# A change to a kernel

A Trainium2 kernel in Tile for eight cores. Each change is traced through the code before it is run; then its result is given, and at the end why.

## The inputs

From the reference program:

~~~python
kernel_name = 'mk_seq_postln_d1_jaxref_r8_343fdb'
_drawn_inputs = setup_float32
def setup_float32(seed: int=0):
    np.random.seed(seed)
    _w = jnp.asarray
    def _L0_attn_setup():
        import jax, jax.numpy as jnp
        import numpy as np
        NUM_HEADS = 16
        HIDDEN = 128
        HEAD_DIM = HIDDEN // NUM_HEADS
        B, L = (2, 256)
        key = jax.random.key(0)
        ks = jax.random.split(key, 5)
        scale = 1.0 / np.sqrt(HIDDEN)
        return {'x': jax.random.normal(ks[0], (B, L, HIDDEN), dtype=jnp.float32), 'Wq': jax.random.normal(ks[1], (HIDDEN, HIDDEN), dtype=jnp.float32) * scale, 'Wk': jax.random.normal(ks[2], (HIDDEN, HIDDEN), dtype=jnp.float32) * scale, 'Wv': jax.random.normal(ks[3], (HIDDEN, HIDDEN), dtype=jnp.float32) * scale, 'Wo': jax.random.normal(ks[4], (HIDDEN, HIDDEN), dtype=jnp.float32) * scale}
    _L0_attn_in = _L0_attn_setup()
    def _L0_ffn_setup():
        import jax, jax.numpy as jnp
        import numpy as np
        B, L, D = (2, 128, 128)
        HID, E, K = (256, 8, 2)
        key = jax.random.key(0)
        ks = jax.random.split(key, 4)
        std = 0.02
        return {'x': jax.random.normal(ks[0], (B, L, D), dtype=jnp.float32), 'router_scale': jnp.ones((D,), dtype=jnp.float32), 'router_w': jax.random.normal(ks[1], (D, E), dtype=jnp.float32) * std, 'gating_w': jax.random.normal(ks[2], (E, 2, HID, D), dtype=jnp.float32) * std, 'linear_w': jax.random.normal(ks[3], (E, HID, D), dtype=jnp.float32) * std, 'per_expert_scale': jnp.ones((E,), dtype=jnp.float32)}
    _L0_ffn_in = _L0_ffn_setup()
    _d = {'L0_attn_x': _L0_attn_in['x'], 'L0_attn_Wq': _L0_attn_in['Wq'], 'L0_attn_Wk': _L0_attn_in['Wk'], 'L0_attn_Wv': _L0_attn_in['Wv'], 'L0_attn_Wo': _L0_attn_in['Wo'], 'L0_ffn_router_scale': _L0_ffn_in['router_scale'], 'L0_ffn_router_w': _L0_ffn_in['router_w'], 'L0_ffn_gating_w': _L0_ffn_in['gating_w'], 'L0_ffn_linear_w': _L0_ffn_in['linear_w'], 'L0_ffn_per_expert_scale': _L0_ffn_in['per_expert_scale']}
    _x0 = _d['L0_attn_x']
    _d['L0_attn_x'] = jax.random.normal(jax.random.fold_in(jax.random.key(0), 1), (1, 2048, 128), dtype=_x0.dtype)
    del _x0
    return _d
def setup_float32(seed=0):
    import zlib
    import numpy as np
    out = dict(_drawn_inputs(seed))
    spreads = {'L0_ffn_router_scale': (1.0, 0.6), 'L0_ffn_per_expert_scale': (1.0, 0.6)}
    factors = {'L0_attn_Wq': 3.459,
     'L0_ffn_router_w': 8.0,
     'L0_ffn_gating_w': 8.0,
     'L0_ffn_linear_w': 8.0}
    for name, (base, spread) in spreads.items():
        noise = np.random.default_rng([zlib.crc32(name.encode()), seed]).standard_normal(out[name].shape)
        drawn = base * np.exp(spread * noise) if base else spread * noise
        out[name] = jnp.asarray(drawn.astype(out[name].dtype))
    for name, factor in factors.items():
        out[name] = (out[name] * factor).astype(out[name].dtype)
    return out
def setup_inputs():
    return {k: jnp.asarray(v).astype(jnp.bfloat16) for k, v in setup_float32(0).items()}
~~~

## The kernel

This version passes the check below.

~~~python
from contextlib import ExitStack
import numpy as np
import ml_dtypes
import concourse.bass as bass
import concourse.tile as tile
from concourse import mybir
from concourse.libnrt import (
    PhysicalAddress,
    get_dma_mask_from_physical,
    logical_to_physical_core_id,
)
BF = mybir.dt.bfloat16
F32 = mybir.dt.float32
F16 = mybir.dt.float16
SCALE = 0.125
ALU = mybir.AluOpType
ACT = mybir.ActivationFunctionType
N = 8
P = 128
E = 8
def input_shard_spec():
    return {"L0_attn_x": (None, ("core_a", "core_b", "hbm"), None)}
def chip_plan(arm):
    node = arm.node_id_4 & 1
    base = arm.logical - arm.logical % N
    me = arm.logical % N
    phys = [logical_to_physical_core_id(base + r, node, trn_type="TRN2") for r in range(N)]
    assert phys[me] % 8 == arm.pa.pnc
    return me, phys
def dst_of(ap, phys, sem):
    pa = PhysicalAddress.from_phys(phys)
    return bass.Dst(ap, rid=pa.rid, pnc=pa.pnc, write_sem=sem)
def bits(mask, n, taken):
    out = 0
    for e in range(16):
        if n and (mask >> e) & 1 and not (taken >> e) & 1:
            out |= 1 << e
            n -= 1
    assert n == 0
    return out
def spread_masks(me, phys):
    taken, masks = 0, {}
    far = [r for r in range(N) if get_dma_mask_from_physical(phys[me], phys[r]) != 0xFFFF]
    for r in far + [r for r in range(N) if r not in far]:
        m = bits(get_dma_mask_from_physical(phys[me], phys[r]), 2, taken)
        taken |= m
        masks[r] = m
    return masks
def const_table():
    i = np.arange(P)
    causal = (i[:, None] % 64 <= np.arange(64)[None, :]).astype(np.float32)
    block = (i[:, None] // 8 == np.arange(16)[None, :]).astype(np.float32)
    block = np.repeat(block[:, :, None], 9, axis=2).reshape(P, 144)
    hm = ((i[:, None] // 8) % 4 == np.arange(4)[None, :]).astype(np.float32)
    iota = np.tile(np.arange(8)[None, :], (P, 2)).astype(np.float32)
    pad = np.zeros((P, 28), np.float32)
    return np.concatenate([causal, block, hm, iota, pad], axis=1).astype(ml_dtypes.bfloat16)
def kernel(tc, ins, outs):
    body(tc, ins, outs)
def body(tc, ins, outs):
    nc = tc.nc
    x = ins["L0_attn_x"][0]
    out = outs[0][0]
    v, s, g, pe = nc.vector, nc.scalar, nc.gpsimd, nc.tensor
    eng = mybir.EngineType
    order = ExitStack()
    order.enter_context(tc.manual_schedule(engines={eng.PE, eng.Pool, eng.SP, eng.DVE, eng.Activation}))
    with (
        tc.tile_pool(name="sb", bufs=1) as sb,
        tc.tile_pool(name="wk", bufs=3) as wk,
        tc.tile_pool(name="pA", bufs=4, space=bass.MemoryType.PSUM) as pA,
        tc.tile_pool(name="pB", bufs=2, space=bass.MemoryType.PSUM) as pB,
        tc.tile_pool(name="pY", bufs=2, space=bass.MemoryType.PSUM) as pY,
    ):
        def bank(name, pool=pA):
            return pool.tile([P, 512], F32, tag="t", name=name)
        def bankh(name, pool=pB, dt=BF):
            return pool.tile([P, 1024], dt, tag="t", name=name)
        cst_d = nc.inline_tensor(const_table(), name="cst")
        cst = sb.tile([P, 256], BF, name="cst")
        xr = sb.tile([P, 2, P], BF, name="xr")
        wst = sb.tile([P, 4, P], BF, name="wst")
        gw = sb.tile([P, E, 2, 2, P], BF, name="gw")
        lw = sb.tile([P, E, 2, P], BF, name="lw")
        rw = sb.tile([P, E], BF, name="rw")
        rs = sb.tile([P, 1], BF, name="rs")
        pes = sb.tile([P, E], BF, name="pes")
        gsrc = ins["L0_ffn_gating_w"][:].rearrange("e t (p c) d -> p (e t) (c d)", c=2)
        lsrc = ins["L0_ffn_linear_w"][:].rearrange("e (p c) d -> p e (c d)", c=2)
        nc.sync.dma_start(out=xr[:].rearrange("p i d -> p (i d)"), in_=x.rearrange("(p i) d -> p (i d)", i=2))
        nc.sync.dma_start(out=wst[:, 0, :], in_=ins["L0_attn_Wk"][:, :])
        nc.sync.dma_start(out=wst[:, 2, :], in_=ins["L0_attn_Wv"][:, :])
        nc.sync.dma_start(out=wst[:, 1, :], in_=ins["L0_attn_Wq"][:, :])
        nc.sync.dma_start(out=cst[:], in_=cst_d[:, :])
        nc.sync.dma_start(out=wst[:, 3, :], in_=ins["L0_attn_Wo"][:, :])
        def load_gating(q):
            return nc.sync.dma_start(
                out=gw[:, 2 * q : 2 * q + 2].rearrange("p e t c d -> p (e t) (c d)"), in_=gsrc[:, 4 * q : 4 * q + 4]
            )
        def load_linear():
            return nc.sync.dma_start(out=lw[:].rearrange("p e c d -> p e (c d)"), in_=lsrc)
        def behind(load, ins):
            tc.add_manual_dep(
                load.ins, ins.ins.name, mybir.DependencyInfo(mybir.DependencyClass.Sync, mybir.DependencyReason.DATA),
                reason="the exchange goes ahead of other transfers",
            )
        load_gating(0)
        load_gating(1)
        nc.sync.dma_start(out=rw[:], in_=ins["L0_ffn_router_w"][:, :])
        nc.sync.dma_start(out=rs[:], in_=ins["L0_ffn_router_scale"][:].unsqueeze(1))
        nc.sync.dma_start(out=pes[:], in_=ins["L0_ffn_per_expert_scale"][:].unsqueeze(0).to_broadcast([P, E]))
        load_gating(2)
        load_gating(3)
        causal, block, hmask = cst[:, 0:64], cst[:, 64:208], cst[:, 208:212]
        iota = cst[:, 212:228].rearrange("p (k e) -> p k e", k=2)
        ident = sb.tile([P, P], BF, name="ident")
        ident16 = sb.tile([P, P], F16, name="ident16")
        cenb = sb.tile([P, P], BF, name="cenb")
        cen = sb.tile([P, P], F32, name="cen")
        slots = sb.tile([P, N, 9], F32, name="slots")
        every = sb.tile([64, 2, N, 256], BF, name="every")
        zero = sb.tile([2, 32], F16, name="zero")
        junk = sb.tile([2, N, 32], F16, name="junk")
        ones = sb.tile([1, P], BF, name="ones")
        zrow = sb.tile([P, 144], BF, name="zrow")
        one3 = sb.tile([P, P], BF, name="one3")
        epsc = sb.tile([P, 1], BF, name="epsc")
        parts, left = [], float(np.sqrt(np.float64(1e-5) * P))
        for _ in range(3):
            parts.append(float(np.asarray(left, ml_dtypes.bfloat16)))
            left -= parts[-1]
        onec = sb.tile([1, 256], BF, name="onec")
        vext = sb.tile([P, 2, 16, 9], F16, name="vext")
        stats = sb.tile([P, 9], F32, name="stats")
        nhalf = sb.tile([P, 2], F32, name="nhalf")
        HUGE = 2.0**127
        needle = sb.tile([P, 2, 8], F32, name="needle")
        neg1 = sb.tile([P, 1], F32, name="neg1")
        g.memset(ident[:], 1.0)
        g.affine_select(ident[:], ident[:], [[-1, P]], ALU.is_equal, 0.0, base=0, channel_multiplier=1)
        g.memset(slots[:], 0.0)
        g.memset(zero[:], 0.0)
        v.memset(onec[:], SCALE)
        v.memset(ones[:], 1.0)
        v.memset(zrow[:], 0.0)
        v.memset(every[:, 0].rearrange("p a d -> p (a d)").bitcast(F32), 0.0)
        g.memset(every[:, 1].rearrange("p a d -> p (a d)").bitcast(F32), 0.0)
        stack = ExitStack()
        cc = stack.enter_context(tc.collective(replica_groups=[list(range(N))], shared_outs=[slots[:], every[:], junk[:]], sems=4))
        v.memset(neg1[:], float(np.log(SCALE) - 1.0))
        v.tensor_copy(ident16[:], ident[:])
        v.tensor_scalar(cen[:], ident[:], -1.0 / P, None, op0=ALU.add)
        v.tensor_copy(cenb[:], cen[:])
        v.tensor_scalar(cen[:], cen[:], ((1.0 + 1e-6) * P) ** -0.5, None, op0=ALU.mult)
        v.memset(one3[:], 1.0)
        g.memset(vext[:, :, :, 8:9], 1.0)
        g.memset(nhalf[:], -0.5)
        g.memset(needle[:], HUGE)
        g.memset(stats[:, 6:8], 0.0)
        g.memset(stats[:, 8:9], 1e-5 * P)
        g.memset(epsc[:], 0.0)
        for k in range(3):
            g.affine_select(epsc[:], epsc[:], [[0, 1]], ALU.not_equal, parts[k], base=-k, channel_multiplier=1)
        xT = sb.tile([P, 256], BF, name="xT")
        xTp = sb.tile([P, 2, P], BF, name="xTp")
        wT = sb.tile([P, 3, P], BF, name="wT")
        woT = sb.tile([P, P], F16, name="woT")
        pk = bank("pk")
        pv = bank("pv")
        pq = bank("pq")
        warm = bank("warm")
        def keep_warm(n):
            for _ in range(n):
                pe.matmul(warm[:, 0:128], lhsT=ident[:], rhs=ident[:], start=True, stop=True)
        pe.matmul(pk[:, 0:256], lhsT=ones[:], rhs=onec[:], start=True, stop=False)
        pe.matmul(pq[:, 0:256], lhsT=ones[:], rhs=onec[:], start=True, stop=False)
        keep_warm(11)
        pt = bankh("pt")
        pwk, pwv, pwq = bankh("pwk", pY), bankh("pwv", pY), bankh("pwq")
        for i in range(2):
            pe.transpose(pt[:, i * 128 : i * 128 + 128], xr[:, i, :], ident[:])
        v.tensor_copy(xT[:].rearrange("d (p i) -> d i p", i=2), pt[:, 0:256].rearrange("d (i p) -> d i p", i=2))
        keep_warm(1)
        pe.transpose(pwk[:, 0:128], wst[:, 0, :], ident[:])
        s.mul(wT[:, 0, :], pwk[:, 0:128], SCALE)
        pe.transpose(pwv[:, 0:128], wst[:, 2, :], ident[:])
        v.tensor_copy(wT[:, 2, :], pwv[:, 0:128])
        keep_warm(3)
        for i in range(2):
            pe.matmul(pk[:, i * 128 : i * 128 + 128], lhsT=xT[:, i * 128 : i * 128 + 128], rhs=wT[:, 0, :], start=False, stop=(i == 1))
        ek = wk.tile([P, 256], F32, name="ek")
        s.activation(ek[:], pk[:, 0:256], ACT.Exp, bias=neg1[:], scale=1.0 / SCALE)
        pe.transpose(pwq[:, 0:128], wst[:, 1, :], ident[:])
        v.tensor_scalar(wT[:, 1, :], pwq[:, 0:128], SCALE, None, op0=ALU.mult)
        for i in range(2):
            pe.matmul(pv[:, i * 128 : i * 128 + 128], lhsT=xT[:, i * 128 : i * 128 + 128], rhs=wT[:, 2, :], start=True, stop=True)
        v.tensor_copy(vext[:, :, :, 0:8], pv[:, 0:256].rearrange("p (i h e) -> p i h e", i=2, e=8))
        phk = sb.tile([P, 2, P], F16, name="phk")
        v.scalar_tensor_tensor(phk[:].rearrange("p i d -> p (i d)"), ek[:], SCALE, pk[:, 0:256], op0=ALU.min, op1=ALU.max)
        keep_warm(2)
        pe.matmul(pq[:, 0:256], lhsT=wT[:, 1, :], rhs=xT[:], start=False, stop=True)
        pe.matmul(warm[:, 256:384], lhsT=wst[:, 3, :], rhs=cenb[:], start=True, stop=True)
        keep_warm(3)
        pst = bank("pst", pB)
        ve = vext[:].rearrange("p i h e -> p i (h e)")
        for i in range(2):
            pe.matmul(pst[:, 0:144], lhsT=phk[:, i, :], rhs=ve[:, i], start=(i == 0), stop=(i == 1))
        own = wk.tile([P, 16, 9], F32, name="own")
        mine = sb.tile([P, 9], F32, name="mine")
        eq = wk.tile([P, 256], F32, name="eq")
        s.activation(eq[:], pq[:, 0:256], ACT.Exp, bias=neg1[:], scale=1.0 / SCALE)
        qT = sb.tile([P, 256], F16, name="qT")
        v.scalar_tensor_tensor(qT[:], eq[:], SCALE, pq[:, 0:256], op0=ALU.min, op1=ALU.max)
        v.tensor_tensor(own[:].rearrange("p h e -> p (h e)"), pst[:, 0:144], block, op=ALU.mult)
        qx = sb.tile([P, 4, 256], F16, name="qx")
        def spread_q(j):
            v.tensor_scalar(qx[:, j, 0:128], qT[:, 0:128], hmask[:, j : j + 1], None, op0=ALU.mult)
        spread_q(0)
        g.tensor_tensor(qx[:, 3, 0:128], qT[:, 0:128], hmask[:, 3:4].to_broadcast([P, P]), op=ALU.mult)
        made_mine = v.tensor_reduce(mine[:], own[:].rearrange("p h e -> p e h"), mybir.AxisListType.X, ALU.add)
        behind(load_linear(), made_mine)
        spread_q(1)
        spread_q(2)
        rwf = sb.tile([P, E], F32, name="rwf")
        g.tensor_tensor(rwf[:], rw[:], rs[:].to_broadcast([P, E]), op=ALU.mult)
        for arm in tc.SwitchCoreId([mybir.EngineType.Pool], n=256):
            me, phys = chip_plan(arm)
            masks = spread_masks(me, phys)
            tr = []
            for r in range(N):
                m = masks[r]
                if r > me:
                    tr.append(bass.RemoteDMATransfer(dma_engine_mask=m, srcs=[mine[:]], dsts=[dst_of(slots[:, me, :], phys[r], cc.sems[0].sem)]))
                else:
                    tr.append(bass.RemoteDMATransfer(dma_engine_mask=m, srcs=[zero[:]], dsts=[dst_of(junk[:, me, :], phys[r], cc.sems[0].sem)]))
            cc.remote_dma_fused(tr)
        pkT = bankh("pkT", pA, dt=F16)
        for i in range(2):
            pe.transpose(pkT[:, i * 128 : i * 128 + 128], phk[:, i, :], ident16[:])
        kT = sb.tile([P, 256], F16, name="kT")
        s.copy(kT[:], pkT[:, 0:256])
        s.copy(woT[:], warm[:, 256:384])
        g.tensor_tensor(
            qx[:, :, 128:256], qT[:, 128:256].unsqueeze(1).to_broadcast([P, 4, P]),
            hmask.unsqueeze(2).to_broadcast([P, 4, P]), op=ALU.mult,
        )
        pre = sb.tile([P, 3, 144], F16, name="pre")
        pss = bank("pss", pB)
        raw = sb.tile([P, 288], F16, name="raw")
        def sum_states():
            for c, (i, n) in enumerate(((0, 64), (0, 128), (1, 64))):
                pe.matmul(pss[:, c * 144 : c * 144 + 144], lhsT=phk[0:n, i, :], rhs=ve[0:n, i], start=True, stop=True)
        def pre_states(e, lo, n):
            e.tensor_tensor(
                pre[:, lo : lo + n], pss[:, lo * 144 : (lo + n) * 144].rearrange("p (c f) -> p c f", c=n),
                block.unsqueeze(1).to_broadcast([P, n, 144]), op=ALU.mult,
            )
        class T:
            pass
        tl = [T(), T()]
        def pre_rest():
            s.copy(raw[:], pss[:, 144:432])
            g.tensor_tensor(
                pre[:, 1:3], raw[:].rearrange("p (c f) -> p c f", c=2), block.unsqueeze(1).to_broadcast([P, 2, 144]), op=ALU.mult
            )
        gT = sb.tile([P, E, 2, 2, P], BF, name="gT")
        pg = [None] * 4
        def turn_gating(k, lo=0, hi=8):
            if lo == 0:
                pg[k] = bankh("pg", pY)
            for c in range(lo, hi):
                e = 2 * k + c // 4
                pe.transpose(pg[k][:, c * 128 : c * 128 + 128], gw[:, e, c % 4 // 2, c % 2, :], ident[:])
        def copy_gating(k):
            s.copy(gT[:, 2 * k : 2 * k + 2].rearrange("p e t c h -> p (e t c h)"), pg[k][:])
        def load_gelu():
            tiny = sb.tile([1, 1], F32, name="tiny")
            s.activation(tiny[:], gT[0:1, 3, 1, 1, 127:128], ACT.Gelu_apprx_tanh)
        rh = sb.tile([P, 2, E], BF, name="rh")
        wa = sb.tile([P, 2, E], BF, name="wa")
        pesh = sb.tile([P, E], F32, name="pesh")
        def router_weights():
            tl[0].pr = pr = bank("pr", pB)
            pe.matmul(pr[:, 0:8], lhsT=cen[:], rhs=rwf[:], start=True, stop=True)
        def split(dst, lo, k):
            pr = tl[0].pr[:, lo : lo + 8]
            if k == 0:
                v.tensor_copy(dst[:, 0, :], pr)
            else:
                v.tensor_tensor(dst[:, 1, :], pr, dst[:, 0, :], op=ALU.subtract)
        def router_weights2():
            pr = tl[0].pr
            for k in range(2):
                pe.matmul(pr[:, 16:24], lhsT=wst[:, 3, :], rhs=rh[:, k, :], start=(k == 0), stop=(k == 1))
        sm = sb.tile([P, 2, 16, 64], F16, name="sm")
        x1T = sb.tile([P, 2, P], F16, name="x1T")
        x1c = sb.tile([P, 2, E, P], F16, name="x1c")
        comb = sb.tile([P, 2, E], F16, name="comb")
        ps = {}
        wy = []
        def warm_y(n):
            if not wy:
                wy.append(bank("warm_y", pY))
            while n > 0:
                w = min(n, 4)
                pe.matmul(wy[0][:, 0 : w * 128], lhsT=ident[:], rhs=wst[:, 0:w, :].rearrange("p k d -> p (k d)"), start=True, stop=True)
                n -= w
        def scores(i, q):
            p_ = ps[i, q] = bank("psc")
            for ch in range(2):
                t0 = i * 128 + ch * 64
                pe.matmul(
                    p_[64 * ch : 64 * ch + 64, 0:256],
                    lhsT=kT[32 * q : 32 * q + 32, t0 : t0 + 64], rhs=qx[32 * q : 32 * q + 32, :, t0 : t0 + 64],
                    start=True, stop=True, tile_position=(32 * q, 64 * ch),
                )
        def mask(i, q, e=v):
            p_ = ps[i, q]
            e.tensor_tensor(
                sm[:, i, 4 * q : 4 * q + 4, :], p_[:, 0:256].rearrange("p (j t) -> p j t", j=4),
                causal.unsqueeze(1).to_broadcast([P, 4, 64]), op=ALU.mult,
            )
        def before(i):
            t = tl[i]
            t.po = bank("po")
            if i == 1:
                pe.matmul(t.po[:, 0:144], lhsT=qT[:, 128:256], rhs=pre[:, 1, :], start=True, stop=False)
            else:
                pe.matmul(t.po[:, 0:144], lhsT=ident[:], rhs=zrow[:], start=True, stop=False)
            pe.matmul(
                t.po[64:128, 0:144], lhsT=qT[:, i * 128 + 64 : i * 128 + 128], rhs=pre[:, 2 * i, :],
                start=False, stop=False, tile_position=(0, 64),
            )
        def ahead(i):
            pe.matmul(tl[i].po[:, 0:144], lhsT=qT[:, i * 128 : i * 128 + 128], rhs=ext[:], start=False, stop=True)
        def local(i, lo=0, hi=16):
            t = tl[i]
            for h in range(lo, hi):
                for ch in range(2):
                    a = 64 * ch
                    pe.matmul(
                        t.po[a : a + 64, h * 9 : h * 9 + 9], lhsT=sm[a : a + 64, i, h, :], rhs=vext[a : a + 64, i, h, :],
                        start=False, stop=False, tile_position=(a, a),
                    )
        def recip(i):
            t = tl[i]
            t.rec = wk.tile([P, 16], F32, name="rec")
            v.reciprocal(t.rec[:].unsqueeze(2), t.po[:, 0:144].rearrange("p (h e) -> p h e", e=9)[:, :, 8:9])
        def divide(i):
            t = tl[i]
            po3 = t.po[:, 0:144].rearrange("p (h e) -> p h e", e=9)
            t.o = wk.tile([P, P], F16, name="o_")
            v.scalar_tensor_tensor(
                t.o[:].rearrange("p (h e) -> p h e", e=8), t.rec[:].unsqueeze(2).to_broadcast([P, 16, 8]), 1e6 / (SCALE * SCALE),
                po3[:, :, 0:8], op0=ALU.min, op1=ALU.mult,
            )
        def turn(i):
            t = tl[i]
            t.poT = bankh("poT", (pB, pY)[i], dt=F16)
            pe.transpose(t.poT[:, 0:128], t.o[:], ident16[:])
        def turned(i):
            t = tl[i]
            t.oT = wk.tile([P, P], F16, name="oT")
            v.tensor_copy(t.oT[:].rearrange("d (two p) -> d p two", two=2), t.poT[:, 0:128].rearrange("d (p two) -> d p two", two=2))
        def resid_x(i):
            t = tl[i]
            t.ph = moe_bank(2) if i else bank("ph")
            pe.matmul(t.ph[:, 0:128], lhsT=xTp[:, i, :], rhs=cenb[:], start=True, stop=False)
            pe.matmul(t.ph[:, 128:129], lhsT=one3[:], rhs=epsc[:], start=False, stop=False)
            if i:
                resid_x_logits(i)
        def resid_x_logits(i):
            t = tl[i]
            t.pl = t.ph[:, 136:144] if i else t.poT[:, 512:528].bitcast(F32)
            for k in range(2):
                pe.matmul(t.pl, lhsT=xTp[:, i, :], rhs=rh[:, k, :], start=(i == 0 and k == 0), stop=False)
        def resid_o(i):
            t = tl[i]
            pe.matmul(t.ph[:, 0:128], lhsT=t.oT[:], rhs=woT[:], start=False, stop=(i == 0))
            if not i:
                resid_x_logits(i)
            for k in range(2):
                pe.matmul(t.pl, lhsT=t.oT[:], rhs=wa[:, k, :], start=False, stop=(k == 1))
        def norm1(i):
            t = tl[i]
            sq = wk.tile([P, P + 1], F32, name="sq")
            t.r = wk.tile([P, 2], F32, name="rr")
            s.activation(sq[:], t.ph[:, 0:129], ACT.Square, scale=float(P) ** -0.5, accum_out=t.r[:, 0:1])
            e2 = 1e-11 / (1.0 + 1e-6)
            if i == 0:
                t.v2 = wk.tile([P, 1], F32, name="v2")
                t.r0 = wk.tile([P, 1], F32, name="r0")[:]
                g.tensor_tensor(t.r0, t.r[:, 0:1], nhalf[:, 0:1], op=ALU.pow)
                v.tensor_scalar(t.v2[:], t.r[:, 0:1], e2 - 1e-5, e2, op0=ALU.add, op1=ALU.max)
                g.tensor_tensor(t.r[:, 1:2], t.v2[:], nhalf[:, 0:1], op=ALU.pow)
            else:
                t.r0 = t.r[:, 0:1]
                g.tensor_scalar(t.r[:, 1:2], t.r[:, 0:1], e2 - 1e-5, e2, op0=ALU.add, op1=ALU.max)
                g.tensor_tensor(t.r[:], t.r[:], nhalf[:], op=ALU.pow)
        def keep(i):
            t = tl[i]
            t.h = wk.tile([P, P], F16, name="h16")
            s.copy(t.h[:], t.ph[:, 0:128])
        def logits(i):
            t = tl[i]
            t.lg = wk.tile([P, E], F32, name="lg")
            v.tensor_copy(t.lg[:], t.pl)
        def largest(i):
            t = tl[i]
            t.top = wk.tile([P, 8], F32, name="top")
            v.max(t.top[:], t.pl)
        def norm1b(i):
            t = tl[i]
            t.diag = wk.tile([P, P], F16, name="diag")
            if i:
                g.tensor_tensor(t.diag[:], ident16[:], t.r0.to_broadcast([P, P]), op=ALU.mult)
            else:
                v.tensor_scalar(t.diag[:], ident16[:], t.r0, None, op0=ALU.mult)
        def norm1c(i, now=True):
            t = tl[i]
            t.px = moe_bank(4) if i else bank("px", pB)
            pe.matmul(t.px[:, 0:128], lhsT=t.h[:], rhs=t.diag[:], start=True, stop=True)
            if now:
                norm1c2(i)
        def norm1c2(i):
            s.copy(x1T[:, i, :], tl[i].px[:, 0:128])
        def midway(i):
            t = tl[i]
            t.mid = wk.tile([P, 1], F32, name="mid")
            v.tensor_tensor(t.mid[:], t.top[:, 0:1], t.top[:, 1:2], op=ALU.add)
        def shift(i):
            t = tl[i]
            t.lgc = wk.tile([P, E], F32, name="lgc")
            v.scalar_tensor_tensor(t.lgc[:], t.mid[:].to_broadcast([P, E]), -0.5, t.lg[:], op0=ALU.mult, op1=ALU.add)
        def route(i):
            t = tl[i]
            v.tensor_copy(needle[:, i, 0:2], t.top[:, 0:2])
            t.rep = wk.tile([P, E], F32, name="rep")
        def chosen(i):
            t = tl[i]
            v.match_replace(t.rep[:], needle[:, i, :], t.lg[:], HUGE)
        def chosen2(i):
            t = tl[i]
            t.m = wk.tile([P, E], F32, name="m")
            v.scalar_tensor_tensor(t.m[:], t.rep[:], HUGE, pesh[:], op0=ALU.is_equal, op1=ALU.mult)
        def squash(i):
            t = tl[i]
            t.th = wk.tile([P, E], F32, name="th")
            s.activation(t.th[:], t.lgc[:], ACT.Tanh, scale=t.r[:, 1:2])
        def weights(i):
            t = tl[i]
            v.scalar_tensor_tensor(comb[:, i, :], t.th[:], 1.0, t.m[:], op0=ALU.add, op1=ALU.mult)
        pcs = {}
        def combine(i, lo, n, pool=pB):
            pc = pcs[i, lo] = moe_bank(pool) if isinstance(pool, int) else bank("pc", pool)
            for k in range(n):
                pe.matmul(pc[:, k * 128 : k * 128 + 128], lhsT=comb[:, i, lo + k : lo + k + 1].to_broadcast([P, P]), rhs=ident16[:], start=True, stop=True)
        def combine_beside(i, lo, n):
            pc = pcs[i, lo] = pcs[i, 2][:, 256:512]
            for k in range(n):
                pe.matmul(pc[:, k * 128 : k * 128 + 128], lhsT=comb[:, i, lo + k : lo + k + 1].to_broadcast([P, P]), rhs=ident16[:], start=True, stop=True)
        def combine_on(i, lo, off, n):
            pc = pcs[i, lo]
            for k in range(off, off + n):
                pe.matmul(pc[:, k * 128 : k * 128 + 128], lhsT=comb[:, i, lo + k : lo + k + 1].to_broadcast([P, P]), rhs=ident16[:], start=True, stop=True)
        def some(tile_, n):
            return tile_.rearrange("p (k t) -> p k t", k=n)
        def combined(i, lo, n, off=0):
            v.tensor_tensor(
                x1c[:, i, lo + off : lo + off + n, :], some(pcs[i, lo][:, off * 128 : (off + n) * 128], n),
                x1T[:, i, :].unsqueeze(1).to_broadcast([P, n, P]), op=ALU.mult,
            )
        cbs = {}
        def copied(i, lo, n, off=0):
            if not off:
                cbs[i, lo] = wk.tile([P, 4, P], F16, name="cb")
            s.copy(cbs[i, lo][:, off : off + n, :], some(pcs[i, lo][:, off * 128 : (off + n) * 128], n))
        def scaled(i, lo, n, off=0):
            g.tensor_tensor(
                x1c[:, i, lo + off : lo + off + n, :], cbs[i, lo][:, off : off + n, :],
                x1T[:, i, :].unsqueeze(1).to_broadcast([P, n, P]), op=ALU.mult,
            )
        ga = sb.tile([P, 2, 4, 512], BF, name="ga")
        banks = {}
        def moe_bank(name):
            if name == "Y":
                return pcs[1, 2]
            if name == "Z":
                return pcs[1, 4]
            if name not in banks:
                banks[name] = bank(f"m{name}", pB if name > 3 else pA)
            return banks[name]
        p0s = {}
        def gelu(i, u):
            s.activation(ga[:, i, u, :], p0s[i, u][:], ACT.Gelu_apprx_tanh)
        def gate0(i, u, b, now=True):
            p0 = moe_bank(b)
            for k in range(4):
                pe.matmul(p0[:, k * 128 : k * 128 + 128], lhsT=gT[:, 2 * u + k // 2, 0, k % 2, :], rhs=x1T[:, i, :], start=True, stop=True)
            p0s[i, u] = p0
            if now:
                gelu(i, u)
        p1s, ats = {}, {}
        def gate1(i, u, b):
            p1 = moe_bank(b)
            for k in range(4):
                pe.matmul(p1[:, k * 128 : k * 128 + 128], lhsT=gT[:, 2 * u + k // 2, 1, k % 2, :], rhs=x1c[:, i, 2 * u + k // 2, :], start=True, stop=True)
            p1s[i, u] = p1
        def act(i, u):
            at = ats[i, u] = sb.tile([P, 512], BF, name=f"at{i}{u}")
            if (i, u) == (0, 1):
                for lo in (0, 256):
                    v.tensor_tensor(at[:, lo : lo + 256], ga[:, i, u, lo : lo + 256], up[:, lo : lo + 256], op=ALU.mult)
                return
            cuts = (0, 384, 512) if (i, u) == (1, 3) else (0, 512)
            for lo, hi in zip(cuts, cuts[1:]):
                v.tensor_tensor(at[:, lo:hi], ga[:, i, u, lo:hi], p1s[i, u][:, lo:hi], op=ALU.mult)
        up = sb.tile([P, 512], BF, name="up")
        def up_copied():
            s.copy(up[:], p1s[0, 1][:])
        def lin(i, u, ks=range(4)):
            at = ats[i, u]
            if i == 1 and u == 0:
                lin_start(1)
            for k in ks:
                pe.matmul(tl[i].py[:, 0:128], lhsT=at[:, k * 128 : k * 128 + 128], rhs=lw[:, 2 * u + k // 2, k % 2, :], start=False, stop=(u == 3 and k == 3))
        def lin_start(i):
            tl[i].py = pcs[1, 0] if i else bank("py", pY)
            pe.matmul(tl[i].py[:, 0:128], lhsT=x1T[:, i, :], rhs=ident16[:], start=True, stop=False)
        y = sb.tile([P, 2, P], BF, name="y")
        def norm2_mean():
            t = tl[0]
            t.sq2 = wk.tile([P, P], F32, name="sq2")
            t.nm = wk.tile([P, 1], F32, name="nm")
            s.activation(t.sq2[:], t.py[:, 0:128], ACT.Copy, scale=-1.0 / P, accum_out=t.nm[:])
        def norm2_var():
            t = tl[0]
            t.rr = wk.tile([P, 1], F32, name="rr2")
            s.activation(t.sq2[:], t.py[:, 0:128], ACT.Square, bias=t.nm[:], accum_out=t.rr[:])
            g.tensor_scalar(t.rr[:], t.rr[:], 1.0 / P, 1e-5, op0=ALU.mult, op1=ALU.add)
            g.tensor_tensor(t.rr[:], t.rr[:], nhalf[:, 0:1], op=ALU.pow)
            t.ctr = wk.tile([P, P], F32, name="ctr")
            s.activation(t.ctr[:], t.py[:, 0:128], ACT.Identity, bias=t.nm[:])
        def norm2_scale():
            t = tl[0]
            s.mul(y[:, 0, :], t.ctr[:], t.rr[:])
        def norm2():
            o = tl[1].py[:, 0:128]
            v.bn_stats(stats[:, 0:6], o)
            mv = wk.tile([P, 2], F32, name="mv")
            v.bn_aggr(mv[:], stats[:])
            t = tl[1]
            t.rr = wk.tile([P, 1], F32, name="rr3")
            g.tensor_tensor(t.rr[:], mv[:, 1:2], nhalf[:, 0:1], op=ALU.pow)
            t.ctr = wk.tile([P, P], F32, name="ctr")
            v.tensor_scalar(t.ctr[:], o, mv[:, 0:1], None, op0=ALU.subtract)
        def norm2b():
            t = tl[1]
            t.done = v.tensor_scalar(y[:, 1, :], t.ctr[:], t.rr[:], None, op0=ALU.mult)
        def gather(i):
            sem = cc.sems[1 + i]
            for arm in tc.SwitchCoreId([mybir.EngineType.Pool], n=256):
                me, phys = chip_plan(arm)
                m = get_dma_mask_from_physical(phys[me], phys[0])
                tr = []
                for two, half in ((0, 0x0FF0), (1, 0xF00F)):
                    dst = every[:, i, me, two * 128 : two * 128 + 128]
                    tr.append(bass.RemoteDMATransfer(dma_engine_mask=m & half, srcs=[y[64 * two : 64 * two + 64, i, :]], dsts=[dst_of(dst, phys[0], sem.sem)]))
                cc.remote_dma_fused(tr, local_sem=None if i else cc.sems[3])
                if me == 0:
                    total = sum(get_dma_mask_from_physical(phys[r], phys[0]).bit_count() for r in range(N))
                    cc.wait_inc(sem, total, acquire=[every[:, i]])
        def sent():
            for arm in tc.SwitchCoreId([mybir.EngineType.Pool], n=256):
                me, phys = chip_plan(arm)
                m = get_dma_mask_from_physical(phys[me], phys[0])
                cc.wait_inc(cc.sems[3], m.bit_count(), acquire_for_writing=[y[:, 0]], block_collective=True)
        def store(i):
            st = nc.sync.dma_start(out=out.rearrange("(r i p two) d -> i p r (two d)", i=2, p=64, two=2)[i], in_=every[:, i])
            if i == 0:
                behind(st, tl[1].done)
        g.tensor_copy(xTp[:].rearrange("d i (two p) -> d i p two", two=2), xT[:].rearrange("d (i p two) -> d i p two", i=2, two=2))
        ext = sb.tile([P, 144], F16, name="ext")
        tot = sb.tile([P, 9], F32, name="tot")
        def collect():
            cc.wait_inc(cc.sems[0], 16, acquire=[slots[:], junk[:]])
            v.tensor_reduce(tot[:], slots[:].rearrange("p r e -> p e r"), mybir.AxisListType.X, ALU.add)
        def collect2():
            v.tensor_tensor(
                ext[:].rearrange("p (h e) -> p h e", e=9), block.rearrange("p (h e) -> p h e", e=9),
                tot[:].unsqueeze(1).to_broadcast([P, 16, 9]), op=ALU.mult,
            )
        g.tensor_scalar(pesh[:], pes[:], 0.5, None, op0=ALU.mult)
        turn_gating(0)
        copy_gating(0)
        sum_states()
        turn_gating(1, 0, 4)
        scores(0, 0)
        scores(0, 1)
        turn_gating(1, 4, 8)
        copy_gating(1)
        pre_states(v, 0, 1)
        scores(0, 2)
        mask(0, 0)
        mask(0, 1)
        scores(0, 3)
        router_weights()
        split(rh, 0, 0)
        turn_gating(2)
        copy_gating(2)
        mask(0, 2)
        split(rh, 0, 1)
        pre_rest()
        load_gelu()
        before(0)
        local(0, 0, 8)
        router_weights2()
        local(0, 8, 12)
        collect()
        mask(0, 3)
        collect2()
        local(0, 12, 16)
        ahead(0)
        split(wa, 16, 0)
        split(wa, 16, 1)
        scores(1, 0)
        scores(1, 1)
        scores(1, 2)
        recip(0)
        turn_gating(3)
        divide(0)
        mask(1, 0)
        turn(0)
        turned(0)
        resid_x(0)
        warm_y(6)
        resid_o(0)
        warm_y(4)
        scores(1, 3)
        before(1)
        mask(1, 1)
        mask(1, 2)
        norm1(0)
        keep(0)
        copy_gating(3)
        local(1, 0, 8)
        largest(0)
        logits(0)
        mask(1, 3)
        local(1, 8, 16)
        midway(0)
        route(0)
        norm1b(0)
        shift(0)
        chosen(0)
        squash(0)
        norm1c(0)
        ahead(1)
        chosen2(0)
        weights(0)
        recip(1)
        divide(1)
        warm_y(2)
        resid_x(1)
        combine(0, 0, 2)
        combine(0, 4, 2, pY)
        copied(0, 4, 2)
        scaled(0, 4, 2)
        gate0(0, 0, 0)
        turn(1)
        combine(0, 2, 2)
        gate0(0, 1, 1)
        combine_on(0, 4, 2, 2)
        combined(0, 0, 2)
        turned(1)
        combined(0, 2, 2)
        combined(0, 4, 2, 2)
        gate1(0, 0, 3)
        act(0, 0)
        resid_o(1)
        norm1(1)
        keep(1)
        gate1(0, 1, 4)
        up_copied()
        gate0(0, 2, 0)
        gate1(0, 2, 5)
        largest(1)
        logits(1)
        route(1)
        midway(1)
        chosen(1)
        shift(1)
        chosen2(1)
        act(0, 1)
        squash(1)
        norm1b(1)
        gate0(0, 3, 3)
        gate1(0, 3, 2)
        lin_start(0)
        lin(0, 0)
        lin(0, 1, (0, 1))
        norm1c(1)
        lin(0, 1, (2, 3))
        weights(1)
        act(0, 2)
        combine(1, 2, 2, 0)
        copied(1, 2, 2)
        scaled(1, 2, 2)
        combine(1, 0, 2, 1)
        combined(1, 0, 2)
        act(0, 3)
        combine(1, 4, 2, pY)
        copied(1, 4, 2)
        scaled(1, 4, 2)
        gate0(1, 0, 4)
        gate0(1, 1, 3, False)
        combine_beside(1, 6, 2)
        copied(1, 6, 2)
        scaled(1, 6, 2)
        gelu(1, 1)
        gate1(1, 0, 5)
        act(1, 0)
        lin(0, 2, (0, 1, 2))
        gate0(1, 2, 4)
        gate1(1, 1, "Y")
        act(1, 1)
        gate0(1, 3, 2)
        gate1(1, 2, "Z")
        act(1, 2)
        lin(0, 2, (3,))
        lin(0, 3)
        gate1(1, 3, 5)
        act(1, 3)
        norm2_mean()
        norm2_var()
        lin(1, 0)
        lin(1, 1)
        norm2_scale()
        lin(1, 2)
        lin(1, 3)
        norm2()
        gather(0)
        norm2b()
        gather(1)
        sent()
        order.close()
        stack.close()
        for i in range(2):
            store(i)
~~~

## The check

Each version is built for the chip and then run in the instruction-level simulator with its race detector on. The run must end, and the outputs must be finite and agree with the reference within bounds. A version can fail by a data race, a semaphore race, a deadlock, NaN or inf, wrong values, a read of memory that it has not written, or a refusal by the build. The simulator fills memory that was never written with NaN and refuses most reads of bytes that still belong to an earlier tile. Tile gives a tile its slot at its first write; tiles of one tag take their slots in the order in which the code first writes them, while other ready work may be reordered; a deadlock over slots is found when the kernel is built.

## Change 1, to the kernel above

~~~diff
--- before.py
+++ after.py
@@ -155,6 +155,9 @@
         v.memset(one3[:], 1.0)
         g.memset(vext[:, :, :, 8:9], 1.0)
         g.memset(nhalf[:], -0.5)
+        eps2 = sb.tile([P, 2], F32, name="eps2")
+        g.memset(eps2[:, 0:1], 1e-5)
+        g.memset(eps2[:, 1:2], 1e-11 / (1.0 + 1e-6))
         g.memset(needle[:], HUGE)
         g.memset(stats[:, 6:8], 0.0)
         g.memset(stats[:, 8:9], 1e-5 * P)
@@ -385,7 +388,11 @@
             t = tl[i]
             sq = wk.tile([P, P + 1], F32, name="sq")
             t.r = wk.tile([P, 2], F32, name="rr")
-            s.activation(sq[:], t.ph[:, 0:129], ACT.Square, scale=float(P) ** -0.5, accum_out=t.r[:, 0:1])
+            if i:
+                t.var = wk.tile([P, 1], F32, name="var1")
+                s.activation(sq[:, 0:128], t.ph[:, 0:128], ACT.Square, scale=float(P) ** -0.5, accum_out=t.var[:])
+            else:
+                s.activation(sq[:], t.ph[:, 0:129], ACT.Square, scale=float(P) ** -0.5, accum_out=t.r[:, 0:1])
             e2 = 1e-11 / (1.0 + 1e-6)
             if i == 0:
                 t.v2 = wk.tile([P, 1], F32, name="v2")
@@ -395,8 +402,7 @@
                 g.tensor_tensor(t.r[:, 1:2], t.v2[:], nhalf[:, 0:1], op=ALU.pow)
             else:
                 t.r0 = t.r[:, 0:1]
-                g.tensor_scalar(t.r[:, 1:2], t.r[:, 0:1], e2 - 1e-5, e2, op0=ALU.add, op1=ALU.max)
-                g.tensor_tensor(t.r[:], t.r[:], nhalf[:], op=ALU.pow)
+                g.tensor_scalar(t.r[:], eps2[:], t.var[:], -0.5, op0=ALU.add, op1=ALU.pow)
         def keep(i):
             t = tl[i]
             t.h = wk.tile([P, P], F16, name="h16")
~~~

### Trace

1. Hunks, in order.
 - Hunk 1 adds `eps2`, a [P, 2] F32 tile in `sb` with its own tag, filled by two Pool memsets: 1e-5 in column 0 and about 1e-11 in column 1.
 - Hunk 2, in `norm1`, for i = 1 only: the Square reads 128 columns of `t.ph` instead of 129, and its accumulator goes to a new `wk` tile `var1` [P, 1].
 - Hunk 3, for i = 1 only: two Pool instructions become one `tensor_scalar` with input `eps2`, pointer scalar `t.var[:]`, immediate -0.5, and operations add then pow, writing all of `t.r`.

2. Which calls take the new path? `norm1(0)` has i = 0, so the `else` keeps the old Square, and the `if i == 0` branch still reads `t.r[:, 0:1]` written by it. `e2` is still defined ahead of both branches. Only `norm1(1)` changes.

3. Do the numbers agree for i = 1? In the old form, column 128 of `t.ph` came from `pe.matmul(t.ph[:, 128:129], lhsT=one3[:], rhs=epsc[:], ...)`. `epsc` holds three parts summing to sqrt(1e-5·128), so its square times 1/128 adds 1e-5. The old accumulator was var + 1e-5, and its pow gave (var + 1e-5)^-0.5.
 The old column 1 was max(var + 1e-5 + e2 - 1e-5, e2) = var + e2. The new column 0 is 1e-5 + var and the new column 1 is e2 + var, each to -0.5. A sum of squares is not negative, so the dropped max had no work beyond rounding. Both bases stay positive, and pow yields no NaN. Same values up to fp32 rounding.

4. Does the scale still mean a mean of squares? `scale=float(P) ** -0.5` squares to 1/128, and 128 columns are summed. The mean is already removed through `cenb` and the centred `woT`, as before.

5. Is every byte written before it is read? `eps2[:, 0:1]` and `eps2[:, 1:2]` together cover both columns on 128 partitions, in Pool code far ahead of `norm1(1)`. `t.var` is written by `accum_out=t.var[:]` in the instruction just above its reader. `sq[:, 128]` is now unwritten for i = 1, but nothing reads `sq`. All of `t.r` is written by the one `tensor_scalar(t.r[:], ...)`.

6. Do the readers of `t.r` still find it? `t.r0 = t.r[:, 0:1]` stays, and `norm1b(1)` reads it on Pool through `to_broadcast`. `squash(1)` reads `t.r[:, 1:2]` on ScalarE as scale. Both are issued later than `norm1(1)`, and Tile tracks these tiles. The memsets and their reader are both on Pool; the Trainium skill's GPSIMD page warns that consecutive Pool instructions are no barrier between cores, but these tiles use the same partitions on each core, and Tile places the semaphores anyway.

7. Is the new Pool instruction legal? Output, input and scalar are all SBUF tiles, so the rule that GpSimd has no PSUM access is kept. Shapes are [P, 2] in, [P, 2] out and [P, 1] scalar, all F32. Pow on Pool is used in this kernel through `tensor_tensor`, and `g.tensor_scalar` with two operations is used with immediates. A pointer scalar mixed with an immediate on Pool is not printed elsewhere; the Trainium skill does not say that it is refused. That remains a small doubt about the build.

8. Is the ScalarE instruction legal? It reads PSUM and writes F32 SBUF with a separate [P, 1] accumulator, the form `norm2_var` also has with `t.rr`. The slice `sq[:, 0:128]` matches the 128 columns of `t.ph`.

9. Could slots or order deadlock? `var1` is first written once, against three slots. `rr` gets two tiles against three slots; its second one is now first written by Pool rather than ScalarE, still after the first. On Pool one instruction depends on ScalarE's Square, just as the removed first one did. On ScalarE the Square still comes ahead of `keep(1)`. No new cycle appears.

10. Does the unread PSUM column matter? For i = 1 column 128 of bank `m2` is still written in an open accumulation group, and the logits at 136:144 lie beside it in that bank. The matmuls and their flags are untouched, so the written bits are as before. `gate1(0, 3, 2)` takes the bank later, after the same ScalarE and VectorE readers.

11. Weighing: no fault was found on any schedule. The riskiest new access is Pool's read of `t.var`, closed by `accum_out=t.var[:]` just above it under Tile's tracking. The doubt left is the build's view of the Pool pointer scalar with pow. A pass is the forecast.

Verdict before the run: it passes the check (chance of passing: 88 in 100).

### Result

The version was refused by the build.

~~~text
AssertionError: tensor_scalar on nc.gpsimd: op0=add and op1=pow must each be one of bypass, add, subtract, mult, max, min, is_equal, is_gt, is_ge, is_le, is_lt, the Pool engine's TENSOR_SCALAR op set (neuron-cc: NCC_IXCG966 "Instruction engine check failed (Pool)"; a bit-vector op pair is a Vector-engine-only form there, NCC_IBIR766). not_equal and the bit-vector ops run on nc.vector.tensor_scalar; divide, pow, mod and abs_max on neither engine's tensor_scalar
~~~

## Trying a fix

The message refuses `tensor_scalar` on `nc.gpsimd` with op0=add and op1=pow: add is in the printed Pool set, pow is not, and pow is on neither engine's `tensor_scalar`. The only such call is the change's last line in `norm1`, `g.tensor_scalar(t.r[:], eps2[:], t.var[:], -0.5, op0=ALU.add, op1=ALU.pow)`. Step 7 of the trace doubted the pointer scalar and took pow as usable, though the kernel raises to a power only through `g.tensor_tensor` with `nhalf`. A repair can form both sums `eps2` + `t.var` and then take the power by `tensor_tensor`. Moving the call to VectorE would not help, since pow is missing there too. Using `tensor_tensor` for the add as well, with `t.var` broadcast to two columns, avoids the unprinted pointer scalar. No other `tensor_scalar` names pow.

~~~diff
--- before.py
+++ after.py
@@ -403,5 +403,6 @@
             else:
                 t.r0 = t.r[:, 0:1]
-                g.tensor_scalar(t.r[:], eps2[:], t.var[:], -0.5, op0=ALU.add, op1=ALU.pow)
+                g.tensor_tensor(t.r[:], eps2[:], t.var[:].to_broadcast([P, 2]), op=ALU.add)
+                g.tensor_tensor(t.r[:], t.r[:], nhalf[:], op=ALU.pow)
         def keep(i):
             t = tl[i]
~~~

Both Pool instructions use forms already printed: a [P, 1] operand broadcast in `tensor_tensor`, and the original power over `t.r` and `nhalf`. The sums are var + 1e-5 and var + e2, both positive, so the values match the old ones up to rounding. The Pool order has two instructions again, as before the change, and no new tile appears. What remains is a second refusal hidden by the first, which looks unlikely. Chance of passing: 93 in 100.

The patched version passed the check.

The run confirms that the cause is cured: the build takes the split form and the outputs stay within bounds (the patched version was not run on a chip). It adds no more order than the original pair had. `eps2`, `t.var` and the Square over 128 columns are kept; the merge into one Pool instruction is given up. The refused call's pointer scalar was not tested alone.

## Why change 1 failed

The deciding rule comes from the build's own assertion: each operation of a Pool `tensor_scalar` must be in that instruction's set, whatever other instructions of the engine accept. Before the change these lines kept to it, because the add and the max went through `tensor_scalar` and the power was a separate `tensor_tensor` with the exponent read from a tile.

The trace in hindsight. Step 7 went wrong. It accepted the new Pool instruction by joining two separate facts: "Pow on Pool is used in this kernel through `tensor_tensor`, and `g.tensor_scalar` with two operations is used with immediates." It assumed that an operation allowed in one Pool instruction is allowed in another. Its doubt went to the pointer scalar mixed with an immediate, of which the message says nothing; step 11 does name pow, but only beside that pointer scalar.

The printed code held a hint. Every `pow` in the passing kernel is a `g.tensor_tensor` against `nhalf`, a tile filled with -0.5 for that use, while its `tensor_scalar` calls on Pool use only add, max and mult. A constant tile in place of an immediate -0.5 suggests that the immediate form was unavailable. The sums of step 3 were sound: the patched version forms the same ones and passed.

To carry over. When a change gives a Pool `tensor_scalar` new operations, by merging instructions or otherwise, check `op0` and `op1` each against that instruction's own operation set; the use of `pow` in `tensor_tensor` on the same engine does not show that `tensor_scalar` takes it.
